# A change to a kernel

A Trainium2 kernel in raw Bass. Each change is traced through the code before it is run; then its result is given, and at the end why.

## The inputs

From the reference program:

~~~python
kernel_name = 'mk_gnn_preln_d4_gnn_r16_af5de2'
~~~

The reference program's inputs, by name, type and shape:

~~~text
x: float32 [3125, 512]
src: int32 [53125]
dst: int32 [53125]
edge_weight: float32 [53125]
L0_gnn_W: float32 [512, 512]
L1_gnn_W: float32 [512, 512]
L1_gnn_b: float32 [512]
L2_gnn_W1: float32 [512, 512]
L2_gnn_b1: float32 [512]
L2_gnn_W2: float32 [512, 512]
L2_gnn_b2: float32 [512]
L3_gnn_Ws: float32 [8, 512, 64]
L3_gnn_Wb: float32 [8, 64]
L3_gnn_a_w: float32 [8, 128]
L3_gnn_a_b: float32 [8]
~~~

## The kernel

This version passes the check below. Parts that the changes do not touch are left out, as marked.

~~~python
import numpy as np
import concourse.bass as bass
from concourse import mybir
from contextlib import ExitStack
F32 = mybir.dt.float32
# ... lines 6 to 11 stand in the diff
class Order:
    def __init__(self, sem):
        self.sem, self.n = sem, 0
    def mark(self, instruction):
        instruction.then_inc(self.sem, 1)
        self.n += 1
def build(nc, x_in, src_in, dst_in, w_in, W0_in, W1_in, b1_in, G1_in, g1_in, G2_in, g2_in,
          Ws_in, Wb_in, aw_in, ab_in, out):
    N, D = x_in.shape
    E = src_in.shape[0]
    H, _, DP = Ws_in.shape
    TN = 125
    TILES = N // TN
    CE = 128
    CHUNKS = -(-E // CE)
    STEPS = CHUNKS + TILES - 1
    RB = 4
    RS = STEPS // RB
    KB = D // 128
    EC = 4
    EP = CHUNKS // EC
    EROW = EC * CE
    RING = 12
    SELS = 8
    AHEAD = 4
    SCALE_AHEAD = 2
    SB = 4
    SGROUPS = STEPS // SB
    NAGG = 4
# ... lines 41 to 46 left out
    US = (NG - PG) * UG
    NSG = NG - PG
    PAIRS = UG // 2
    TC = 20
    TCS = STEPS // TC
    TP = 7
# ... lines 53 to 58 stand in the diff
    ZERO_FIRST = 8
    PLACES_AT = 10
    TABLES_AT = 12
# ... lines 62 to 68 stand in the diff
    assert STEPS % SB == 0 and SELS % SB == 0 and STEPS % SELS == 0
    assert KB * D == 2 * H * CE and NG * UG == STEPS and STEPS % TC == 0 and TC * 3 * H <= 512 and US % 2 == 0 and US // 2 <= 128
    assert TILES * TN == N and RB * RS == STEPS and EP * EC == CHUNKS and KB * 128 == D and H * DP == D
    assert NSG * PAIRS * TP >= STEPS
    ctx = ExitStack()
    with ctx:
        def sb(name, shape, dt=F32):
            return ctx.enter_context(nc.sbuf_tensor(name, shape, dt))
        def signal(name):
# ... lines 78 to 84 stand in the diff
        x = sb("x", [128, TILES, D])
        acc = sb("acc", [128, TILES, D])
        ring = sb("ring", [CE, RING, D])
        big = sb("big", [128, 5632])
        stage = sb("stage", [128, 5 * D])
        sel = sb("sel", [CE, SELS, TN])
        wh = sb("wh", [128, KB, D], F32R)
        wl = sb("wl", [128, KB, D], F32R)
        hTh = sb("hTh", [128, 2, KB, TN], F32R)
        hTl = sb("hTl", [128, 2, KB, TN], F32R)
        ident = sb("ident", [128, 128])
        node_iota = sb("node_iota", [128, TN])
        ones = sb("ones", [128, 128])
        eps = sb("eps", [128, 1])
        src_t = sb("src_t", [CE, STEPS], I32)
        dl_t = sb("dl_t", [CE, STEPS])
        w_t = sb("w_t", [CE, STEPS])
        tile_row = sb("tile_row", [1, STEPS], I32)
        dstf = sb("dstf", [RS, RB, CE])
        masked = sb("masked", [RS, RB, CE])
        dis = sb("dis", [TN, TILES])
# ... lines 106 to 108 left out
        bias_bc = sb("bias_bc", [TN, D])
        wa = sb("wa", [128, KB, 2 * H])
        u_all = sb("u_all", [TN, TILES, H])
        src_tile = sb("src_tile", [CE, US])
        place = sb("place", [128, 2])
        sc_bias = sb("sc_bias", [TN, 2 * H])
        ab_bc = sb("ab_bc", [TN, H])
# ... lines 116 to 140 stand in the diff
            return stage[0:TN, (2 + n % 3) * D:(3 + n % 3) * D]
        raw_w = stage[:, 0:KB * D].rearrange("p (k d) -> p k d", k=KB)
        raw_w0 = flat_ring[:, 7 * D:11 * D].rearrange("p (k d) -> p k d", k=KB)
        b2_bc = stage[0:TN, 4 * D:5 * D]
        ed = flat_ring[0:EP, 0:3 * D].bitcast(I32).rearrange("p (c a e) -> p c a e", c=EC, a=3)
        edf = flat_ring[0:EP, 0:3 * D].rearrange("p (c a e) -> p c a e", c=EC, a=3)
        dst_f = flat_ring[0:EP, 3 * D:4 * D]
        dst_junk = flat_ring[0:EP, 4 * D:5 * D]
        step_rows = [flat_ring[0:RS, (3 + b) * D:(3 + b) * D + 3 * CE] for b in range(RB)]
        rsf = big[0:RS, 0:RB * 2 * CE].rearrange("p (b a e) -> p b a e", b=RB, a=2)
        dst_rows = big[0:RS, RB * 2 * CE:RB * 2 * CE + RB * CE // 2].bitcast(BF16).rearrange("p (b e) -> p b e", b=RB)
        hot = big[:, 0:TILES * STEPS // 2].bitcast(BF16).rearrange("p (t i) -> p t i", t=TILES)
# ... lines 153 to 156 left out
        keep, nlast, pf, pb_ = (big[0:RS, n * FW:(n + 1) * FW].rearrange("p (b e) -> p b e", b=RB) for n in range(4))
        row8 = stage[0:H, 0:4 * (STEPS + 2)].rearrange("p (a i) -> p a i", a=4)
        r8x = stage[0:H, 4 * (STEPS + 2):4 * (STEPS + 2) + STEPS]
        raw2 = flat_ring[:, 0:KB * D].rearrange("p (k d) -> p k d", k=KB)
        raw3 = flat_ring[:, KB * D:2 * KB * D].rearrange("p (k d) -> p k d", k=KB)
        raw3h = flat_ring[:, KB * D:2 * KB * D].rearrange("p (k h j) -> p k h j", k=KB, h=H)
# ... lines 163 to 193 left out
        v_own, a_own, g_own = signal("v_own"), signal("a_own"), signal("g_own")
        setup = signal("setup")
        consts = signal("consts")
# ... lines 197 to 206 left out
        tables = signal("tables")
# ... lines 208 to 210 left out
        w_in_sb = signal("w_in_sb")
        b_in_sb = signal("b_in_sb")
        w_hi, w_lo = signal("w_hi"), signal("w_lo")
        w_turned = signal("w_turned")
        ln_mv, ln_std, ln_bias, ln_h = (signal(f"ln_{n}") for n in ("mv", "std", "bias", "h"))
# ... lines 216 to 221 stand in the diff
        deg_turned, deg_rows = signal("deg_turned"), signal("deg_rows")
        deg_hot = signal("deg_hot")
        deg_place = signal("deg_place")
        deg_sum = signal("deg_sum")
        deg, root, dis_ok = signal("deg"), signal("root"), signal("dis_ok")
        got = [signal(f"got{n}") for n in range(RING)]
        sel_ok = signal("sel_ok")
        stepped = signal("stepped")
# ... lines 230 to 260 left out
        def table_value(n):
            return 16 * (n // 3 + 1)
# ... lines 263 to 282 left out
        def vector_program():
            own = Order(v_own)
            def ln_stats(g, t):
                V.wait_ge(x_new if g >= TILES else x_in_sb[t // XQ], g - TILES + 1 if g >= TILES else 16)
                own.mark(V.bn_stats(stats[:, g % 4, :], x[0:TN, t, :]))
                V.wait_ge(v_own, own.n)
                if g >= 4:
                    V.wait_ge(ln_h, g - 3)
                V.bn_aggr(mv[:, g % 4, :], stats[:, g % 4, :]).then_inc(ln_mv, 1)
            def ln_scale(g):
# ... lines 293 to 295 left out
                V.wait_ge(v_own, own.n)
                V.tensor_scalar(out=rstd[:, q, 1:2], in0=mv[:, q, 0:1], scalar1=-1.0,
                                scalar2=rstd[:, q, 0:1], op0=ALU.mult, op1=ALU.mult).then_inc(ln_bias, 1)
            def split_low(of, raw):
                for k in range(KB):
                    V.wait_ge(w_hi, KB * of + k + 1)
                    V.tensor_tensor(wl[:, k, :], raw[:, k, :], wh[:, k, :].bitcast(F32), ALU.subtract).then_inc(w_lo, 1)
            def rows_low(g, relu=False):
# ... lines 304 to 307 left out
                if relu:
                    V.scalar_tensor_tensor(out=low, in0=b, scalar=0.0, in1=high, op0=ALU.max,
                                           op1=ALU.subtract).then_inc(pj_lo, 1)
                else:
                    V.tensor_tensor(low, b, high, ALU.subtract).then_inc(pj_lo, 1)
            def aggregate(layer, beside, scale=None):
                first = STEPS * layer
                for i in range(STEPS + AHEAD):
                    j = i - AHEAD
                    n = first + i
                    if i < STEPS and layer == 0:
                        if i >= SELS:
                            V.wait_ge(stepped, i - SELS + 1)
                        V.tensor_scalar(out=sel[:, i % SELS, :], in0=node_iota[:, :], scalar1=dl_t[:, i:i + 1],
# ... lines 322 to 329 stand in the diff
                        continue
                    t = step_tile(V, "v", j)
                    V.wait_ge(stepped, first + j + 1)
                    if first + j:
                        V.wait_ge(added, first + j)
                    part = acc[0:TN, bass.ds(t, 1), :].rearrange("p a d -> p (a d)")
                    V.tensor_tensor(part, part, bank[(first + j) % NAGG][0:TN, :], ALU.add).then_inc(added, 1)
                    next(beside, None)
                for _ in beside:
                    pass
            for a, value in ((0, 0), (1, FAR), (2, 0)):
# ... lines 341 to 353 stand in the diff
                V.wait_ge(v_own, own.n)
                for t in range(1, TILES):
                    if t > 1:
                        V.wait_ge(counted, t - 1)
                    V.tensor_scalar(out=dst_junk, in0=dst_f, scalar1=float(t * TN), scalar2=None, op0=ALU.is_lt,
                                    op1=ALU.add, accum_out=cnt[:, t - 1:t]).then_inc(counted, 1)
                    if t % 2 == 0:
                        yield
                own.mark(V.tensor_scalar(out=lim[:, :], in0=step_f[:, :], scalar1=1.0, scalar2=float(CE),
                                         op0=ALU.add, op1=ALU.mult))
                V.wait_ge(below, 1)
                own.mark(V.tensor_tensor(thr[:, :], bank[0][:, 0:TILES - 1], tile_f[:, :], ALU.add))
                for b in range(RB):
                    V.wait_ge(v_own, own.n)
                    own.mark(V.tensor_scalar(out=thr_junk[:, :], in0=thr[0:RS, :], scalar1=lim[:, b:b + 1], scalar2=None,
                                             op0=ALU.is_lt, op1=ALU.add, accum_out=tstep[:, b:b + 1]))
                V.wait_ge(v_own, own.n)
                V.tensor_scalar(out=tn_step[:, :], in0=tstep[:, :], scalar1=float(TN), scalar2=None,
                                op0=ALU.mult).then_inc(step_no, 1)
                V.tensor_tensor(gstep[:, :], step_f[:, :], tstep[:, :], ALU.subtract).then_inc(step_no, 1)
# ... lines 374 to 377 left out
                for b in range(RB):
                    ri = step_rows[b].bitcast(I32)
                    own.mark(V.tensor_copy(rsf[:, b, 0, :], ri[:, 0:CE]))
                    own.mark(V.tensor_scalar(out=rsf[:, b, 1, :], in0=ri[:, CE:2 * CE], scalar1=tn_step[:, b:b + 1],
                                             scalar2=None, op0=ALU.subtract))
                    own.mark(V.tensor_copy(dstf[:, b, :], ri[:, CE:2 * CE]))
                V.wait_ge(v_own, own.n)
                V.tensor_copy(dst_rows, rsf[:, :, 1, :]).then_inc(rows_ready, 1)
                yield
# ... lines 387 to 395 stand in the diff
                                                in1=masked[:, :, :], op0=ALU.is_lt, op1=ALU.mult))
                V.wait_ge(v_own, own.n)
                own.mark(V.tensor_scalar(out=masked[:, :, :], in0=masked[:, :, :], scalar1=-1.0,
                                         scalar2=BIG, op0=ALU.add, op1=ALU.mult))
# ... lines 400 to 411 left out
            def degrees():
                own.mark(V.tensor_scalar(out=srcm, in0=dl_t[:, :], scalar1=0.0, scalar2=None, op0=ALU.is_ge))
                V.wait_ge(v_own, own.n)
                own.mark(V.scalar_tensor_tensor(out=srcm, in0=dl_t[:, :], scalar=float(TN), in1=srcm, op0=ALU.is_lt,
                                                op1=ALU.mult))
                V.wait_ge(v_own, own.n)
                own.mark(V.tensor_scalar(out=srcm, in0=srcm, scalar1=-1.0, scalar2=-float(N), op0=ALU.add, op1=ALU.mult))
                yield
                V.wait_ge(v_own, own.n)
                own.mark(V.tensor_tensor(srcm, srcm, src_t[:, :], ALU.add))
                yield
                V.wait_ge(v_own, own.n)
                own.mark(V.tensor_scalar(out=s_hi, in0=srcm, scalar1=float(TN), scalar2=None, op0=ALU.is_ge))
                for t in range(2, TILES + 1):
                    yield
                    V.wait_ge(v_own, own.n)
# ... lines 428 to 430 left out
                V.wait_ge(v_own, own.n)
                V.scalar_tensor_tensor(out=s_lo, in0=s_hi, scalar=float(TN), in1=srcm, op0=ALU.mult,
                                       op1=ALU.subtract).then_inc(deg_lo, 1)
# ... lines 434 to 438 left out
                for t in range(TILES):
                    yield
                    V.tensor_scalar(out=hot[:, t, :], in0=s_hi, scalar1=float(t), scalar2=None,
                                    op0=ALU.is_equal).then_inc(deg_hot, 1)
            def beside_l0():
                work = degrees()
                for j in range(STEPS):
                    next(work, None)
                    if j == DEG_END:
                        V.wait_ge(deg_sum, STEPS)
                        V.tensor_scalar(out=dis[:, :], in0=bank[4][0:TN, 0:TILES], scalar1=1.0, scalar2=None,
                                        op0=ALU.add).then_inc(deg, 1)
# ... lines 451 to 456 stand in the diff
                        V.tensor_tensor(wl[:, k, :], bank[5 + k % 2][:, :], wh[:, k, :].bitcast(F32),
                                        ALU.subtract).then_inc(w_lo, 1)
                    yield
            V.wait_ge(acc_zero, TILES)
            for n in range(TILES - 3, TILES):
                V.wait_ge(table_st[n % 3], table_value(n))
            aggregate(0, beside_l0())
            V.wait_ge(added, STEPS)
            V.wait_ge(w_in_sb, 48)
            for n in range(TILES + 5):
# ... lines 467 to 470 left out
                if t < TILES:
                    V.scalar_tensor_tensor(out=x[0:TN, t, :], in0=acc[0:TN, t, :], scalar=0.0, in1=x[0:TN, t, :],
                                           op0=ALU.max, op1=ALU.add).then_inc(x_new, 1)
                    ln_stats(TILES + t, t)
                t = n - 5
                if 0 <= t < TILES:
                    V.wait_ge(pj_z, TILES + t + 1)
                    if t >= 3:
                        V.wait_ge(scaled1, t - 2)
                    V.tensor_tensor(zbuf(t), bank[6 + (TILES + t) % 2][0:TN, :], bias_bc[:, :], ALU.add).then_inc(pj_out, 1)
# ... lines 481 to 483 left out
            def beside_l1():
                for j in range(STEPS):
                    if j in G1_AT:
                        k = G1_AT.index(j)
                        V.wait_ge(w_hi, 2 * KB + k + 1)
                        V.tensor_tensor(wl[:, k, :], raw_w[:, k, :], wh[:, k, :].bitcast(F32), ALU.subtract).then_inc(w_lo, 1)
                    yield
            for n in range(2 * TILES - 3, 2 * TILES):
                V.wait_ge(table_st[n % 3], table_value(n))
            aggregate(1, beside_l1())
            for n in range(TILES + 3):
# ... lines 495 to 498 left out
                if 0 <= t < TILES:
                    V.wait_ge(relu2, t + 1)
                    V.tensor_tensor(x[0:TN, t, :], x[0:TN, t, :], hbuf(t), ALU.add).then_inc(x_new, 1)
# ... lines 502 to 506 left out
            def beside_l2():
# ... lines 508 to 513 left out
                V.wait_ge(v_own, own.n)
# ... lines 515 to 517 left out
                V.wait_ge(v_own, own.n)
                V.tensor_copy(edge8[:, :, 0, :], dstf[:, :, 0:1].to_broadcast([RS, RB, H])).then_inc(fl_edge, 1)
# ... lines 520 to 561 left out
            def score_weights():
# ... lines 563 to 566 left out
                for s in range(2):
                    for k in range(KB + 1):
# ... lines 569 to 573 left out
                        to = wa[:, k, s * H:(s + 1) * H] if k < KB else sc_bias[:, s * H:(s + 1) * H]
# ... lines 575 to 612 left out
            for n in range(3):
                rests = (t_all[:, :, :], u_all[:, :, :]) if n == 0 else rem
                to = (t3[:, :, n, :], u3[:, n, :, :])
# ... lines 616 to 649 left out
            def target_sum(c):
                V.wait_ge(te_mm, (c + 1) * TC)
                V.tensor_reduce(te[:, c * TC:(c + 1) * TC, :],
                                bank[c % 2][:, 0:TC * 3 * H].rearrange("p (i s h) -> p i h s", s=3, h=H),
                                axis=AX.X, op=ALU.add).then_inc(te_sum, 1)
# ... lines 655 to 748 left out
            for b in range(RB):
                for lane, flag in enumerate((pf, pb_)):
                    V.wait_ge(v_own, own.n)
# ... lines 752 to 754 left out
                V.wait_ge(v_own, own.n)
                V.tensor_tensor(ex[:, b, :, :], zr[:, b, :, :], fr[:, b, :, :], ALU.subtract).then_inc(below_max, 1)
            def scale_low_heads(i):
# ... lines 758 to 760 left out
                V.wait_ge(got[n % RING], got_value(n))
                V.tensor_tensor(slot[:, 0:hv, :], slot[:, 0:hv, :], exps[:, i, 0:hv, None].to_broadcast([CE, hv, DP]),
                                ALU.mult).then_inc(sc_v, 1)
# ... lines 764 to 766 left out
            V.wait_ge(stepped, 4 * STEPS)
            own.mark(V.tensor_scalar(out=rden, in0=denominators, scalar1=0.5, scalar2=None, op0=ALU.max))
            V.wait_ge(v_own, own.n)
            V.wait_ge(added, 4 * STEPS)
            V.reciprocal(rden, rden).then_inc(rden_ok, 1)
            V.wait_ge(rden_ok, 1)
            by_act = 0
            for q in range(5):
                block = range(q * XQ, (q + 1) * XQ)
                for t in block:
                    if divider(t) != "V":
                        continue
                    for h in range(H):
                        at = slice(h * DP, (h + 1) * DP)
                        last = V.scalar_tensor_tensor(out=x[0:TN, t, at], in0=acc[0:TN, t, at], scalar=rden[:, t, h:h + 1],
                                                      in1=x[0:TN, t, at], op0=ALU.mult, op1=ALU.add)
                    last.then_inc(fin_v, 1)
                for t in block:
# ... lines 785 to 788 left out
                    V.tensor_tensor(x[0:TN, t, :], x[0:TN, t, :], acc[0:TN, t, :], ALU.add).then_inc(fin_v, 1)
        def scalar_program():
# ... lines 791 to 795 left out
            def ln_relu(g, t, to):
                q = g % 4
                A.wait_ge(ln_bias, g + 1)
                A.activation(to, x[0:TN, t, :], ACT.Relu, bias=rstd[:, q, 1:2], scale=rstd[:, q, 0:1]).then_inc(ln_h, 1)
            def split_high(of, raw):
                for k in range(KB):
                    A.copy(wh[:, k, :], raw[:, k, :]).then_inc(w_hi, 1)
            def rows_high(g, relu=False):
                A.wait_ge(pj_tr, g + 1)
                if g >= 2:
                    A.wait_ge(pj_z, g - 1)
                A.activation(hTh[:, g % 2, :, :].rearrange("p k n -> p (k n)"), bank[4 + g % 2][:, 0:KB * TN],
                             ACT.Relu if relu else ACT.Copy).then_inc(pj_hi, 1)
            A.dma_start(x[0:TN, 0:XQ, :], x_in[0:XQ * TN, :].rearrange("(t p) d -> p t d", p=TN)).then_inc(x_in_sb[0], 16)
# ... lines 810 to 816 stand in the diff
                    rows_high(t)
                t = n - 1
                if 0 <= t < TILES:
                    A.wait_ge(x_in_sb[t // XQ], 16)
                    if t >= 2:
                        A.wait_ge(pj_tr, t - 1)
                    ln_relu(t, t, hbuf(t))
# ... lines 824 to 827 left out
                if 0 <= t < TILES:
                    A.wait_ge(pj_z, t + 1)
                    if t >= 3:
                        A.wait_ge(table_st[t % 3], table_value(t - 3))
                    A.copy(zbuf(t), bank[6 + t % 2][0:TN, :]).then_inc(pj_out, 1)
            for n in range(TILES - 3, TILES):
                A.wait_ge(table_st[n % 3], table_value(n))
            A.wait_ge(deg_hot, TILES)
            for i in range(STEPS):
                q = i % 4
                own.mark(A.activation(lo_abs[:, q, 0:TN], node_iota[:, :], ACT.Abs, bias=s_lo[:, i:i + 1]))
                A.wait_ge(a_own, own.n)
                if i >= 4:
                    A.wait_ge(deg_sum, i - 3)
                A.activation(lo_hot[:, q, 0:TN], lo_abs[:, q, 0:TN], ACT.Relu, bias=ones[:, 0:1], scale=-1.0).then_inc(deg_place, 1)
            A.wait_ge(deg, 1)
            A.activation(dis[:, :], dis[:, :], ACT.Sqrt).then_inc(root, 1)
# ... lines 845 to 851 stand in the diff
                    rows_high(TILES + t)
                t = n - 1
                if 0 <= t < TILES:
                    A.wait_ge(x_new, t + 1)
                    A.wait_ge(pj_tr, TILES + t - 1)
                    ln_relu(TILES + t, t, hbuf(TILES + t))
# ... lines 858 to 861 left out
                if 0 <= t < TILES:
                    A.wait_ge(pj_out, TILES + t + 1)
                    A.activation(acc[0:TN, t, :], zbuf(t), ACT.Copy, scale=dis[:, t:t + 1]).then_inc(scaled1, 1)
            A.wait_ge(w_in_sb, 64)
            split_high(2, raw_w)
            A.wait_ge(added, 2 * STEPS)
            for n in range(TILES + 3):
                t = n - 2
                if 0 <= t < TILES:
                    ln_root(2 * TILES + t)
                t = n
# ... lines 873 to 879 stand in the diff
                    ln_relu(2 * TILES + t, t, acc[0:TN, t, :])
            A.wait_ge(flags, 1)
            for t in range(TILES):
                rows_high(2 * TILES + t)
# ... lines 884 to 887 left out
            for n in range(TILES + 9):
# ... lines 889 to 895 left out
                if 0 <= t < TILES:
                    A.wait_ge(s_tr, t + 1)
                    A.copy(acc[:, t, 0:KB * TN], bank[2 + t % 2][:, 0:KB * TN]).then_inc(s_rows, 1)
# ... lines 899 to 904 left out
            A.wait_ge(w_in_sb, 192)
            split_high(4, raw3)
            for t in range(TILES):
# ... lines 908 to 910 left out
                A.copy(hTh[:, t % 2, :, :].rearrange("p k n -> p (k n)"), acc[:, t, 0:KB * TN]).then_inc(pj_hi, 1)
            for n in range(4 * TILES - 3, 4 * TILES):
                A.wait_ge(table_st[n % 3], table_value(n))
            A.wait_ge(cont_ok, 2)
            A.wait_ge(pj_z, 5 * TILES)
            for b in range(RB):
                for back, flag in enumerate((cont, cont_back)):
                    A.copy(repeated(b, back).rearrange("p (h e) -> p h e", e=CE),
                           flag[:, b, None, :].to_broadcast([RS, H // 2, CE])).then_inc(cont_rep, 1)
# ... lines 920 to 932 left out
            for i in range(STEPS):
                n = 3 * STEPS + i
                slot = ring[:, n % RING, :].rearrange("p (h j) -> p h j", h=H)
                A.wait_ge(got[n % RING], got_value(n))
                for h in range(HV_ALL - (i % 4 == 0), H):
                    last = A.activation(slot[:, h, :], slot[:, h, :], ACT.Copy, scale=exps[:, i, h:h + 1])
                last.then_inc(sc_a, 1)
            A.wait_ge(rden_ok, 1)
            for t in range(TILES):
                if divider(t) == "A":
                    for h in range(H):
                        at = slice(h * DP, (h + 1) * DP)
                        last = A.activation(acc[0:TN, t, at], acc[0:TN, t, at], ACT.Copy, scale=rden[:, t, h:h + 1])
                    last.then_inc(fin_a, 1)
        def tensor_program():
            def turn_rows(g, rows_ap):
                for k in range(KB):
                    last = P.transpose(bank[4 + g % 2][:, k * TN:(k + 1) * TN], rows_ap[:, k * 128:(k + 1) * 128], ident[0:TN, 0:TN])
                last.then_inc(pj_tr, 1)
            def project(g):
                q = g % 2
                P.wait_ge(pj_lo, g + 1)
                last = None
                for k in range(KB):
                    for n, (a, b) in enumerate(((hTh, wh), (hTh, wl), (hTl, wh))):
                        last = P.matmul(bank[6 + q][0:TN, :], a[:, q, k, :], b[:, k, :], start=(k == 0 and n == 0),
                                        stop=(k == KB - 1 and n == 2))
                last.then_inc(pj_z, 1)
            def aggregate(layer, beside, ready=None, also=None):
                first = STEPS * layer
                for j in range(STEPS):
                    n = first + j
                    if ready is None:
                        P.wait_ge(got[n % RING], got_value(n))
                    else:
                        ready(j)
# ... lines 969 to 981 stand in the diff
                if 0 <= t < TILES:
                    if t >= 2:
                        P.wait_ge(pj_out, t - 1)
                    project(t)
                t = n - 2
                if 0 <= t < TILES:
                    P.wait_ge(ln_h, t + 1)
                    if t >= 2:
                        P.wait_ge(pj_lo, t - 1)
                    turn_rows(t, hbuf(t))
                if n == TABLES_AT:
                    P.wait_ge(counted, TILES - 1)
                    P.matmul(bank[0][:, 0:TILES - 1], ones[0:EP, :], cnt[:, :], start=True, stop=True).then_inc(below, 1)
                if n == TABLES_AT + 2:
                    P.wait_ge(rows_ready, 1)
                    for b in range(RB):
                        for a in range(3):
                            piece = step_rows[b][:, 2 * CE:3 * CE] if a == 2 else rsf[:, b, a, :]
                            P.transpose(bank[a][:, b * RS:(b + 1) * RS], piece, ident[0:RS, 0:RS])
                        last = P.transpose(bank[3][0:1, b * RS:(b + 1) * RS], tstep[:, b:b + 1], ident[0:RS, 0:RS])
                    last.then_inc(rows_turned, 1)
            counted_steps = [0]
            def beside_l0(j):
                if j == SRC_ROWS_AT:
                    P.wait_ge(deg_lo, 1)
                    for k in range(2):
                        half = slice(STEPS - US + k * US // 2, STEPS - US + (k + 1) * US // 2)
                        last = P.transpose(bank[5][0:US // 2, k * CE:(k + 1) * CE], s_lo[:, half], ident[:, :])
                    last.then_inc(deg_turned, 1)
                while counted_steps[0] < min(STEPS, 3 * max(0, j - DEG_FROM) // 2):
                    i = counted_steps[0]
                    if i == 0:
                        P.wait_ge(deg_hot, TILES)
                    P.wait_ge(deg_place, i + 1)
# ... lines 1016 to 1021 stand in the diff
                    if k >= 2:
                        P.wait_ge(w_lo, KB + k - 1)
# ... lines 1024 to 1030 stand in the diff
                t = n - 4
                if 0 <= t < TILES:
                    P.wait_ge(pj_out, TILES + t - 1)
                    project(TILES + t)
                t = n - 2
                if 0 <= t < TILES:
                    P.wait_ge(ln_h, TILES + t + 1)
                    P.wait_ge(pj_lo, TILES + t - 1)
                    turn_rows(TILES + t, hbuf(TILES + t))
            aggregate(1, lambda j: None)
            def beside_l2(j):
                for e, at in enumerate(FLAG_AT):
                    if j == at:
# ... lines 1044 to 1047 left out
                        if 8 <= e < 16:
                            P.transpose(bank[4][0:RS, 0:H], row8[:, 2, 1 + s + b * RS:1 + s + (b + 1) * RS],
                                        ident[0:H, 0:H]).then_inc(fl_turned, 1)
                        else:
                            P.transpose(bank[4][0:H, 0:RS], edge8[:, b, s, :], ident[0:RS, 0:RS]).then_inc(fl_turned, 1)
# ... lines 1053 to 1066 left out
            for n in range(TILES + 9):
# ... lines 1068 to 1081 left out
                if 0 <= t < TILES:
                    P.wait_ge(ln_h, 3 * TILES + t + 1)
                    if t >= 2:
                        P.wait_ge(s_rows, t - 1)
                    for k in range(KB):
                        last = P.transpose(bank[2 + t % 2][:, k * TN:(k + 1) * TN], acc[0:TN, t, k * 128:(k + 1) * 128],
                                           ident[0:TN, 0:TN])
                    last.then_inc(s_tr, 1)
                t = n - 8
                if 0 <= t < TILES:
# ... lines 1092 to 1094 left out
                    for k in range(KB):
                        last = P.matmul(bank[t % 2][0:TN, 0:2 * H], rows_T(t)[:, k, :], wa[:, k, :], start=(k == 0), stop=(k == KB - 1))
# ... lines 1097 to 1116 left out
            def source_product(n):
# ... lines 1118 to 1121 left out
                for i in range(2):
                    j = 2 * (n % PAIRS) + i
                    for part in range(3):
                        last = P.matmul(bank[2 + n % 4][:, i * TH:(i + 1) * TH], sp_hot[k % 3][:, j * CE:(j + 1) * CE],
                                        u3[:, part, :, :].rearrange("p t h -> p (t h)"), start=(part == 0), stop=(part == 2))
                last.then_inc(u_mm, 1)
            def edge_scores(b):
# ... lines 1129 to 1134 left out
                for half in range(2):
# ... lines 1136 to 1138 left out
                    for j in range(4):
                        to = bank[6 + half][0:RS, j * CE:(j + 1) * CE]
                        P.matmul(to, ue[:, b * RS:(b + 1) * RS, h0 + j], ident[:, :], start=True, stop=False)
                        last = P.matmul(to, te[:, b * RS:(b + 1) * RS, h0 + j], ident[:, :], start=False, stop=True)
                    last.then_inc(sc_mm, 1)
# ... lines 1144 to 1152 left out
            for lane in range(2):
                for b in range(RB):
                    last = P.transpose(bank[lane][0:H, b * RS:(b + 1) * RS], edge8[:, b, lane, :], ident[0:RS, 0:RS])
                last.then_inc(end_turned, 1)
            for lane in range(2):
                P.wait_ge(carry, lane + 1)
                for b in range(RB):
                    last = P.transpose(bank[2 + lane][0:RS, b * H:(b + 1) * H], carried[lane][:, b * RS:(b + 1) * RS], ident[0:H, 0:H])
                last.then_inc(carry_turned, 1)
            for b in range(RB):
                P.wait_ge(exped, b + 1)
                for half in range(2):
                    if b:
                        P.wait_ge(alpha_ok, 2 * b + half - 1)
                    for j in range(4):
                        last = P.transpose(bank[6 + half][:, j * RS:(j + 1) * RS], ex[:, b, half * 4 + j, :], ident[0:RS, 0:RS])
                    last.then_inc(ex_turned, 1)
# ... lines 1170 to 1179 left out
        def gpsimd_program():
            own = Order(g_own)
            def gather(layer):
                for i in range(STEPS):
                    n = STEPS * layer + i
                    if n >= RING:
                        G.wait_ge(stepped, n - RING + 1)
                    G.indirect_dma_start(
                        out=ring[:, n % RING, :], out_offset=None, in_=table[layer][:, :],
                        in_offset=bass.IndirectOffsetOnAxis(ap=src_t[:, i:i + 1], axis=0)).then_inc(got[n % RING], 16)
            G.memset(ident[:, :], 0.0).then_inc(setup, 1)
            G.wait_ge(setup, 1)
            G.affine_select(out=ident[:, :], in_=ident[:, :], compare_op=ALU.not_equal, fill=1.0, base=0,
                            pattern=[[-1, 128]], channel_multiplier=1).then_inc(setup, 1)
            G.iota(iota_i[:, :], pattern=[[1, TN]], base=0, channel_multiplier=0).then_inc(setup, 1)
            G.iota(step_i[:, :], pattern=[[RS, RB]], base=0, channel_multiplier=1).then_inc(setup, 1)
            G.iota(place_i[:, :], pattern=[[0, 1]], base=0, channel_multiplier=1).then_inc(setup, 1)
            G.iota(tile_i[:, :], pattern=[[CE, TILES - 1]], base=CE, channel_multiplier=0).then_inc(setup, 1)
            for t in range(TILES):
                if t == ZERO_FIRST:
                    G.wait_ge(step_no, 2)
                    G.wait_ge(rows_out, 16)
                    for b in range(RB):
                        G.indirect_dma_start(
                            out=step_rows[b].bitcast(I32), out_offset=None, in_=edge_rows[:, :],
# ... lines 1205 to 1213 stand in the diff
            G.wait_ge(flags, 1)
            for q in range(2):
                G.wait_ge(u_st[q], 16 * len(range(q, TILES, 2)))
            for i in range(PG * UG):
                G.indirect_dma_start(
                    out=ue[:, i, :], out_offset=None, in_=score_table[:, :],
                    in_offset=bass.IndirectOffsetOnAxis(ap=src_t[:, i:i + 1], axis=0)).then_inc(got_u[i // RS], 16)
            G.wait_ge(carry, 2)
            for t in range(2 * RB * BT, TILES):
                G.memset(acc[0:TN, t, :], 0.0).then_inc(cleared, 1)
            for b in range(RB):
                G.wait_ge(below_max, b + 1)
                for k in range(BT):
                    G.memset(acc[0:TN, b * BT + k, :], 0.0).then_inc(cleared, 1)
                    G.memset(acc[0:TN, (RB + b) * BT + k, :], 0.0).then_inc(cleared, 1)
            G.wait_ge(ex_turned, 2 * RB)
            for n in range(4 * TILES - 3, 4 * TILES):
                G.wait_ge(table_st[n % 3], table_value(n))
            gather(3)
            G.wait_ge(rden_ok, 1)
            for t in range(TILES):
                if divider(t) == "G":
                    heads = acc[0:TN, t, :].rearrange("p (h j) -> p h j", h=H)
                    own.mark(G.tensor_tensor(heads, heads, rden[:, t, :, None].to_broadcast([TN, H, DP]), ALU.mult))
                    G.wait_ge(g_own, own.n)
                    G.tensor_tensor(x[0:TN, t, :], x[0:TN, t, :], acc[0:TN, t, :], ALU.add).then_inc(fin_g, 1)
        def sync_program():
            def store_rows(n, rows_ap):
                layer, t = divmod(n, TILES)
                S.dma_start(table[layer][t * TN:(t + 1) * TN, :], rows_ap).then_inc(table_st[n % 3], 16)
# ... lines 1244 to 1259 left out
            for t in range(TILES):
# ... lines 1261 to 1264 left out
                store_rows(t, zbuf(t))
            S.wait_ge(deg_rows, 1)
            S.dma_start(src_places.rearrange("(k p) e -> p k e", k=2), src_rows.rearrange("p (k e) -> p k e", k=2)).then_inc(src_pl_out, 16)
            S.wait_ge(dis_ok, 1)
            S.wait_ge(src_pl_out, 16)
# ... lines 1270 to 1277 stand in the diff
            S.wait_ge(w_lo, 3 * KB)
# ... lines 1279 to 1286 stand in the diff
                S.dma_start(raw3h[:, k, :, :], Ws_in[:, k * 128:(k + 1) * 128, :].rearrange("h p j -> p h j")).then_inc(w_in_sb, 16)
            for s in range(2):
                S.dma_start(aw_bc[:, s, :, :], aw_in[:, s * DP:(s + 1) * DP].rearrange("(a h) j -> a h j", a=1)
                            .to_broadcast([128, H, DP])).then_inc(w_in_sb, 16)
            S.dma_start(wb_bc, Wb_in.rearrange("(a h) j -> a (h j)", a=1).to_broadcast([TN, D])).then_inc(w_in_sb, 16)
            S.dma_start(ab_bc[:, :], ab_in.rearrange("(a h) -> a h", a=1).to_broadcast([TN, H])).then_inc(w_in_sb, 16)
# ... lines 1293 to 1295 left out
            for t in range(TILES):
                S.wait_ge(pj_out, 3 * TILES + t + 1)
                store_rows(3 * TILES + t, zbuf(3 * TILES + t))
            def load_dst(k):
                if k >= 2:
                    S.wait_ge(dp_ok, k - 1)
                S.dma_start(dp[k % 2], dst_places[k * UG:(k + 1) * UG, :].rearrange("(a i) e -> a (i e)", a=1)
                            .to_broadcast([TN, GW])).then_inc(dp_in[k % 2], 16)
            def load_src(k):
                if k >= 2:
                    S.wait_ge(sp_ok, k - 1)
                S.dma_start(sp[k % 2], src_places[k * UG:(k + 1) * UG, :].rearrange("(a i) e -> a (i e)", a=1)
                            .to_broadcast([TN, GW])).then_inc(sp_in[k % 2], 16)
# ... lines 1309 to 1352 left out
~~~

## The check

Each version is built for the chip and then run in the instruction-level simulator with its race detector on. The run must end, and the outputs must be finite and agree with the reference within bounds. A version can fail by a data race, a semaphore race, a deadlock, NaN or inf, wrong values, a read of memory that it has not written, or a refusal by the build. The simulator fills memory that was never written with NaN and refuses most reads of bytes that still belong to an earlier tile. The race detector takes semaphore waits and drains, with what follows from them, as order. Queue order serves between TensorE's matmuls and transposes, except in the row-tile case below; on another engine it does not order a compute instruction's write after an earlier compute instruction's read, whatever the distance. It also counts as data races, when nothing orders them, two engines on one PSUM bank and 32-partition quadrant, reads included; two matmuls from different row tiles of one tiling mode into one bank and quadrant; and two Pool instructions in which different Q7 cores both read or both write the same 16 partitions, the cores being counted from each operand's start partition. A wait on an engine's compute instruction covers its earlier compute instructions. Most reads of SBUF or PSUM bytes last written under another tensor's name are refused, padding included.

## Change 1, to the kernel above

~~~diff
--- before.py
+++ after.py
@@ -6,6 +6,7 @@
 I32 = mybir.dt.int32
 F32R = mybir.dt.float32r
 BF16 = mybir.dt.bfloat16
+F16 = mybir.dt.float16
 ALU = mybir.AluOpType
 ACT = mybir.ActivationFunctionType
 AX = mybir.AxisListType
@@ -53,6 +54,9 @@
     TH = TILES * H
     SCORES_AFTER = {7: 0, 17: 1, 21: 2}
     SLOPE = 0.2
+    HALVES = (1, 2)
+    TOP = 2.0 ** 14
+    LEAST = 2.0 ** -60
     XQ = TILES // 5
     LOADED = 8
     HV_ALL = H // 2
@@ -62,7 +66,8 @@
     SRC_ROWS_AT = 27
     DEG_FROM = 54
     DEG_END = DEG_FROM + 2 * STEPS // 3 + 2
-    W1_AT = [DEG_END + 12 + 2 * k for k in range(4)]
+    BOUND_AT = DEG_END + 10
+    W1_AT = [BOUND_AT + 10 + 2 * k for k in range(4)]
     G1_AT = [14 + 2 * k for k in range(4)]
     FLAG_AT = [76 + e for e in range(8)] + [85 + e for e in range(8)] + [103 + e for e in range(8)]
     FW = RB * CE
@@ -78,7 +83,8 @@
             return ctx.enter_context(nc.semaphore(name))
         V, A, P, G, S = nc.vector, nc.scalar, nc.tensor, nc.gpsimd, nc.sync
         edge_rows = nc.dram_tensor("edge_rows", (CHUNKS, 3 * CE), I32, kind="Internal").ap()
-        table = [nc.dram_tensor(f"table{n}", (N, D), F32, kind="Internal").ap() for n in range(4)]
+        table = [nc.dram_tensor(f"table{n}", (N, 2 * D) if n in HALVES else (N, D), F16 if n in HALVES else F32,
+                                kind="Internal").ap() for n in range(4)]
         dst_places = nc.dram_tensor("dst_places", (STEPS, CE), BF16, kind="Internal").ap()
         src_places = nc.dram_tensor("src_places", (US, CE), BF16, kind="Internal").ap()
         score_table = nc.dram_tensor("score_table", (N, H), F32, kind="Internal").ap()
@@ -116,25 +122,33 @@
         t_all = sb("t_all", [TN, TILES, H])
         edge8 = sb("edge8", [RS, RB, 2, H])
         back8 = sb("back8", [RS, RB, 2, H])
-        iota_i = sb("iota_i", [128, TN], I32)
+        iota_i = big[:, 2000:2000 + TN].bitcast(I32)
         step_i = sb("step_i", [RS, RB], I32)
         step_f = sb("step_f", [RS, RB])
         place_i = sb("place_i", [128, 1], I32)
         tile_i = sb("tile_i", [128, TILES - 1], I32)
         tile_f = sb("tile_f", [128, TILES - 1])
-        cnt = sb("cnt", [EP, TILES - 1])
-        thr = sb("thr", [128, TILES - 1])
+        cnt = big[0:EP, 2200:2200 + TILES - 1]
+        thr = big[:, 2300:2300 + TILES - 1]
         lim = sb("lim", [RS, RB])
         tstep = sb("tstep", [RS, RB])
         tn_step = sb("tn_step", [RS, RB])
         gstep = sb("gstep", [RS, RB], I32)
-        thr_junk = sb("thr_junk", [RS, TILES - 1])
+        thr_junk = big[0:RS, 2400:2400 + TILES - 1]
+        iota16 = sb("iota16", [128, TN], F16)
+        dl16 = sb("dl16", [CE, STEPS], F16)
+        dis_down = sb("dis_down", [TN, TILES])
+        w1_max = sb("w1_max", [128, KB + 4])
         zero = sb("zero", [RS, CE])
         flags8 = sb("flags8", [H, 2, STEPS])
         bank = [ctx.enter_context(nc.psum_tensor(f"bank{n}", [128, 512], F32)) for n in range(8)]
         flat_ring = ring[:, :, :].rearrange("p a b -> p (a b)")
         flat_acc = acc[:, :, :].rearrange("p a b -> p (a b)")
         flat_sel = sel[:, :, :].rearrange("p a b -> p (a b)")
+        sel16 = flat_sel[:, 0:SELS * TN // 2].bitcast(F16).rearrange("p (a b) -> p a b", b=TN)
+        ring16 = flat_ring.bitcast(F16).rearrange("p (a b) -> p a b", b=2 * D)
+        def halves(n):
+            return ring16[0:TN, n % 3, :]
         def hbuf(n):
             return stage[0:TN, n % 2 * D:(n % 2 + 1) * D]
         def zbuf(n):
@@ -216,6 +230,8 @@
         x_new = signal("x_new")
         pj_tr, pj_hi, pj_lo, pj_z, pj_out = (signal(f"pj_{n}") for n in ("tr", "hi", "lo", "z", "out"))
         scaled1 = signal("scaled1")
+        halved = signal("halved")
+        w1_big, w1_big_turned, w1_bound, w1_bound_all = (signal(f"w1_{n}") for n in ("big", "big_turned", "bound", "bound_all"))
         relu2 = signal("relu2")
         table_st = [signal(f"table_st{n}") for n in range(3)]
         deg_lo = signal("deg_lo")
@@ -322,8 +338,9 @@
                                         scalar2=w_t[:, i:i + 1], op0=ALU.is_equal, op1=ALU.mult).then_inc(sel_ok, 1)
                     elif i < STEPS and i % SB == 0:
                         V.wait_ge(stepped, n + SB - SELS)
-                        V.tensor_tensor(sel[:, n % SELS:n % SELS + SB, :], node_iota[:, None, :].to_broadcast([CE, SB, TN]),
-                                        dl_t[:, i:i + SB, None].to_broadcast([CE, SB, TN]), ALU.is_equal).then_inc(sel_ok, 1)
+                        to, of, at = (sel16, iota16, dl16) if layer in HALVES else (sel, node_iota, dl_t)
+                        V.tensor_tensor(to[:, n % SELS:n % SELS + SB, :], of[:, None, :].to_broadcast([CE, SB, TN]),
+                                        at[:, i:i + SB, None].to_broadcast([CE, SB, TN]), ALU.is_equal).then_inc(sel_ok, 1)
                     if scale is not None and 0 <= i - SCALE_AHEAD < STEPS:
                         scale(i - SCALE_AHEAD)
                     if j < 0:
@@ -341,13 +358,14 @@
                 V.memset(ed[:, :, a, :], value).then_inc(pads, 1)
             V.wait_ge(setup, 6)
             V.tensor_copy(node_iota[:, :], iota_i[:, :]).then_inc(consts, 1)
+            V.tensor_copy(iota16[:, :], iota_i[:, :]).then_inc(consts, 1)
             V.tensor_copy(step_f[:, :], step_i[:, :]).then_inc(consts, 1)
             V.tensor_copy(tile_f[:, :], tile_i[:, :]).then_inc(consts, 1)
             V.tensor_copy(place[:, 0:1], place_i[:, :]).then_inc(consts, 1)
             V.tensor_scalar(out=place[:, 1:2], in0=place_i[:, :], scalar1=-1.0, scalar2=None, op0=ALU.mult).then_inc(consts, 1)
             V.memset(ones[:, :], 1.0).then_inc(consts, 1)
             V.memset(eps[:, :], EPS).then_inc(consts, 1)
-            V.wait_ge(consts, 7)
+            V.wait_ge(consts, 8)
             def step_tables():
                 V.wait_ge(edges_in, 16 * EDGE_DMAS)
                 own.mark(V.tensor_copy(dst_f.rearrange("p (c e) -> p c e", c=EC), ed[:, :, 1, :]))
@@ -387,9 +405,10 @@
                 V.wait_ge(rows_turned, 1)
                 V.tensor_copy(src_t[:, :], bank[0][:, 0:STEPS]).then_inc(tables, 1)
                 V.tensor_copy(dl_t[:, :], bank[1][:, 0:STEPS]).then_inc(tables, 1)
+                V.tensor_copy(dl16[:, :], bank[1][:, 0:STEPS]).then_inc(tables, 1)
                 V.tensor_copy(w_t[:, :], bank[2][:, 0:STEPS]).then_inc(tables, 1)
                 V.tensor_copy(tile_row[:, :], bank[3][0:1, 0:STEPS]).then_inc(tables, 1)
-                V.wait_ge(tables, 4)
+                V.wait_ge(tables, 5)
                 own.mark(V.tensor_scalar(out=masked[:, :, :], in0=rsf[:, :, 1, :], scalar1=0.0, scalar2=None, op0=ALU.is_ge))
                 V.wait_ge(v_own, own.n)
                 own.mark(V.scalar_tensor_tensor(out=masked[:, :, :], in0=rsf[:, :, 1, :], scalar=float(TN),
@@ -451,6 +470,37 @@
                     if j == DEG_END + 1:
                         V.wait_ge(root, 1)
                         V.reciprocal(dis[:, :], dis[:, :]).then_inc(dis_ok, 1)
+                    if BOUND_AT <= j < BOUND_AT + KB:
+                        k = j - BOUND_AT
+                        V.wait_ge(w_in_sb, 48)
+                        own.mark(V.tensor_reduce(w1_max[:, k:k + 1], raw_w[:, k, :], axis=AX.X, op=ALU.max,
+                                                 apply_absolute_value=True))
+                    if j == BOUND_AT + KB:
+                        V.wait_ge(v_own, own.n)
+                        own.mark(V.tensor_reduce(w1_max[0:TN, KB + 1:KB + 2], bias_bc[:, :], axis=AX.X, op=ALU.max,
+                                                 apply_absolute_value=True))
+                        V.tensor_reduce(w1_max[:, KB:KB + 1], w1_max[:, 0:KB], axis=AX.X, op=ALU.max).then_inc(w1_big, 1)
+                    if j == BOUND_AT + KB + 1:
+                        V.wait_ge(w1_big_turned, 1)
+                        V.tensor_reduce(w1_max[0:1, KB + 2:KB + 3], bank[5][0:1, 0:128], axis=AX.X, op=ALU.max).then_inc(w1_bound, 1)
+                    if j == BOUND_AT + KB + 2:
+                        bound, up, down = w1_max[0:TN, KB:KB + 1], w1_max[0:TN, KB + 2:KB + 3], w1_max[0:TN, KB + 3:KB + 4]
+                        V.wait_ge(w1_bound_all, 1)
+                        V.wait_ge(v_own, own.n)
+                        own.mark(V.scalar_tensor_tensor(out=bound, in0=bank[5][0:TN, 0:1], scalar=float(D), in1=w1_max[0:TN, KB + 1:KB + 2],
+                                                        op0=ALU.mult, op1=ALU.add))
+                        V.wait_ge(v_own, own.n)
+                        own.mark(V.tensor_scalar(out=bound, in0=bound, scalar1=LEAST, scalar2=None, op0=ALU.max))
+                        V.wait_ge(v_own, own.n)
+                        own.mark(V.tensor_scalar(out=bound.bitcast(I32), in0=bound.bitcast(I32), scalar1=0x7F800000, scalar2=None,
+                                                 op0=ALU.bitwise_and))
+                        V.wait_ge(v_own, own.n)
+                        own.mark(V.tensor_scalar(out=down, in0=bound, scalar1=1.0 / TOP, scalar2=None, op0=ALU.mult))
+                        V.wait_ge(v_own, own.n)
+                        own.mark(V.reciprocal(up, down))
+                        own.mark(V.tensor_scalar(out=dis_down[:, :], in0=dis[:, :], scalar1=down, scalar2=None, op0=ALU.mult))
+                        V.wait_ge(v_own, own.n)
+                        V.tensor_scalar(out=dis[:, :], in0=dis[:, :], scalar1=up, scalar2=None, op0=ALU.mult).then_inc(dis_ok, 1)
                     if j in W1_AT:
                         k = W1_AT.index(j)
                         V.wait_ge(w_hi, KB + k + 1)
@@ -810,7 +860,7 @@
             A.dma_start(raw_w0, W0_in.rearrange("(k p) d -> p k d", p=128)).then_inc(w_in_sb, 16)
             A.wait_ge(w_in_sb, 16)
             split_high(0, raw_w0)
-            A.wait_ge(consts, 7)
+            A.wait_ge(consts, 8)
             for n in range(TILES + 5):
                 t = n - 3
                 if 0 <= t < TILES:
@@ -845,7 +895,7 @@
             for k in range(KB):
                 A.wait_ge(w_turned, k + 1)
                 A.copy(wh[:, k, :], bank[5 + k % 2][:, :]).then_inc(w_hi, 1)
-            A.wait_ge(dis_ok, 1)
+            A.wait_ge(dis_ok, 2)
             for n in range(TILES + 5):
                 t = n - 3
                 if 0 <= t < TILES:
@@ -873,7 +923,7 @@
                 if t < TILES:
                     if t >= 2:
                         A.wait_ge(x_new, TILES + t - 1)
-                    A.activation(hbuf(t), acc[0:TN, t, :], ACT.Relu, scale=dis[:, t:t + 1]).then_inc(relu2, 1)
+                    A.activation(hbuf(t), acc[0:TN, t, :], ACT.Relu, scale=dis_down[:, t:t + 1]).then_inc(relu2, 1)
                 t = n - 3
                 if 0 <= t < TILES:
                     A.wait_ge(x_new, TILES + t + 1)
@@ -969,13 +1019,18 @@
                     P.wait_ge(sel_ok, sel_value(layer, j))
                     if n >= NAGG:
                         P.wait_ge(added, n - NAGG + 1)
-                    last = P.matmul(bank[n % NAGG][0:TN, :], sel[:, n % SELS, :], ring[:, n % RING, :], start=True, stop=True)
+                    to = bank[n % NAGG][0:TN, :]
+                    if layer in HALVES:
+                        P.matmul(to, sel16[:, n % SELS, :], ring16[:, n % RING, 0:D], start=True, stop=False)
+                        last = P.matmul(to, sel16[:, n % SELS, :], ring16[:, n % RING, D:2 * D], start=False, stop=True)
+                    else:
+                        last = P.matmul(to, sel[:, n % SELS, :], ring[:, n % RING, :], start=True, stop=True)
                     if also is not None:
                         last = also(j, sel[:, n % SELS, :])
                     last.then_inc(stepped, 1)
                     beside(j)
             P.wait_ge(setup, 6)
-            P.wait_ge(consts, 7)
+            P.wait_ge(consts, 8)
             P.wait_ge(w_lo, KB)
             for n in range(TILES + 5):
                 t = n - 4
@@ -1016,6 +1071,12 @@
                     P.matmul(bank[4][0:TN, 0:TILES], lo_hot[:, i % 4, 0:TN], hot[:, :, i],
                              start=(i == 0), stop=(i == STEPS - 1)).then_inc(deg_sum, 1)
                     counted_steps[0] += 1
+                if j == BOUND_AT + KB:
+                    P.wait_ge(w1_big, 1)
+                    P.transpose(bank[5][0:1, 0:128], w1_max[:, KB:KB + 1], ident[:, :]).then_inc(w1_big_turned, 1)
+                if j == BOUND_AT + KB + 1:
+                    P.wait_ge(w1_bound, 1)
+                    P.matmul(bank[5][:, 0:1], ones[0:1, :], w1_max[0:1, KB + 2:KB + 3], start=True, stop=True).then_inc(w1_bound_all, 1)
                 if j + 1 in W1_AT:
                     k = W1_AT.index(j + 1)
                     P.wait_ge(w_in_sb, 48)
@@ -1024,7 +1085,7 @@
                     for m in range(KB):
                         last = P.transpose(bank[5 + k % 2][:, m * 128:(m + 1) * 128], raw_w[:, m, k * 128:(k + 1) * 128], ident[:, :])
                     last.then_inc(w_turned, 1)
-            P.wait_ge(tables, 4)
+            P.wait_ge(tables, 5)
             aggregate(0, beside_l0)
             P.wait_ge(w_lo, 2 * KB)
             for n in range(TILES + 5):
@@ -1205,9 +1266,22 @@
                             in_offset=bass.IndirectOffsetOnAxis(ap=gstep[:, b:b + 1], axis=0)).then_inc(rows_in, 16)
                 G.wait_ge(pj_lo, t + 1)
                 G.memset(acc[0:TN, t, :], 0.0).then_inc(acc_zero, 1)
-            G.wait_ge(tables, 4)
+            G.wait_ge(tables, 5)
             G.wait_ge(rows_turned, 1)
             for layer in range(3):
+                if layer in HALVES:
+                    G.wait_ge(stepped, STEPS * layer)
+                    for t in range(TILES):
+                        n = TILES * layer + t
+                        if layer == 1:
+                            G.wait_ge(scaled1, t + 1)
+                        else:
+                            G.wait_ge(ln_h, n + 1)
+                        if t >= 3:
+                            G.wait_ge(table_st[n % 3], table_value(n - 3))
+                        own.mark(G.tensor_copy(halves(n)[:, 0:D], acc[0:TN, t, :]))
+                        G.wait_ge(g_own, own.n)
+                        G.tensor_tensor(halves(n)[:, D:2 * D], acc[0:TN, t, :], halves(n)[:, 0:D], ALU.subtract).then_inc(halved, 1)
                 for n in range(TILES * layer + TILES - 3, TILES * (layer + 1)):
                     G.wait_ge(table_st[n % 3], table_value(n))
                 gather(layer)
@@ -1270,8 +1344,8 @@
             S.dma_start(raw_w, W1_in.rearrange("(k p) d -> p k d", p=128)).then_inc(w_in_sb, 16)
             S.dma_start(bias_bc[:, :], b1_in.rearrange("(a d) -> a d", a=1).to_broadcast([TN, D])).then_inc(w_in_sb, 16)
             for t in range(TILES):
-                S.wait_ge(scaled1, t + 1)
-                store_rows(TILES + t, acc[0:TN, t, :])
+                S.wait_ge(halved, t + 1)
+                store_rows(TILES + t, halves(TILES + t))
             S.wait_ge(pj_lo, 2 * TILES)
             S.wait_ge(pj_z, 2 * TILES)
             S.dma_start(raw_w, G1_in.rearrange("(k p) d -> p k d", p=128)).then_inc(w_in_sb, 16)
@@ -1279,8 +1353,8 @@
             S.dma_start(bias_bc[:, :], g1_in.rearrange("(a d) -> a d", a=1).to_broadcast([TN, D])).then_inc(b_in_sb, 16)
             S.dma_start(b2_bc, g2_in.rearrange("(a d) -> a d", a=1).to_broadcast([TN, D])).then_inc(b_in_sb, 16)
             for t in range(TILES):
-                S.wait_ge(ln_h, 2 * TILES + t + 1)
-                store_rows(2 * TILES + t, acc[0:TN, t, :])
+                S.wait_ge(halved, TILES + t + 1)
+                store_rows(2 * TILES + t, halves(2 * TILES + t))
             S.wait_ge(stepped, 3 * STEPS)
             S.dma_start(raw2, G2_in.rearrange("(k p) d -> p k d", p=128)).then_inc(b_in_sb, 16)
             for k in range(KB):
~~~

### Trace

1. The diff, in order.
- Adds `F16`; adds `HALVES = (1, 2)`, `TOP`, `LEAST`, `BOUND_AT`; moves `W1_AT` later.
- `table[1]`, `table[2]` become (N, 2*D) F16; the others stay (N, D) F32.
- `iota_i`, `cnt`, `thr`, `thr_junk` become views of `big` at 2000 to 2400 plus widths. New: `iota16`, `dl16`, `dis_down`, `w1_max`. `sel16` and `ring16` are F16 views of `sel` and `ring`; `halves(n)` is a row of `ring16`.
- New semaphores `halved`, `w1_big`, `w1_big_turned`, `w1_bound`, `w1_bound_all`.
- Vector: F16 selection in layers 1 and 2, two extra copies (`consts` 8, `tables` 5), a bound chain on `w1_max` and bank 5, a second `dis_ok`.
- Scalar: waits `consts` 8 and `dis_ok` 2; relu scaled by `dis_down`.
- Tensor: two F16 matmuls per step in layers 1 and 2; a transpose and a matmul into bank 5.
- Pool: splits `acc` into F16 high and low parts before gathers 1 and 2.
- Sync: stores `halves(...)` on `halved` instead of `acc` rows.

2. Sizes. `KB * D == 2 * H * CE` with eight heads (`half * 4 + j`) gives D = 512, KB = 4. STEPS is 416 + 25 - 1 = 440, but lines 41 to 46 and 106 to 108 are left out. The new tensors add 250 + 2*STEPS + 4*TILES + 32 bytes and four old ones leave, so growth is small; the total cannot be formed.

3. Views in `big`. Does `iota_i` (2000 to 2124) meet `rsf` (0 to 1023) or `dst_rows` (1024 to 1279)? No. `cnt`, `thr` and `thr_junk` start at 2200, 2300 and 2400, and each has TILES-1 columns, clear of one another for the tile counts that fit SBUF. `hot` may reach over them, but it is written in `degrees()`. The `iota_i` reads end at `V.wait_ge(consts, 8)`, the Tensor read of `cnt` ends at `V.wait_ge(below, 1)`, and the `thr` reads end at `V.wait_ge(v_own, own.n)`. All writes carry the name `big`. Lines 153 to 156 and 400 to 411 are left out.

4. Counts. Eight `consts` increments: `node_iota`, `iota16`, `step_f`, `tile_f`, `place` twice, `ones`, `eps`. Five `tables` increments: `src_t`, `dl_t`, `dl16`, `w_t`, `tile_row`. The raised waits agree.

5. Selection ring. `sel16` slot s occupies bytes 250s to 250s+249; an F32 slot occupies 500s to 500s+499. At n = STEPS, Vector waits `stepped` STEPS-4 and writes `sel16` slots 0 to 3, bytes 0 to 999, the F32 slots 0 and 1. The last four layer-0 steps read F32 slots 4 to 7. Can layer 3's F32 slots 0 to 3, bytes 0 to 1999, overwrite `sel16` slots 4 to 7 in use? Vector's layer-2 aggregate ends with `V.wait_ge(stepped, first + j + 1)` at j = STEPS-1, so every read is finished.

6. Bound chain. At j = BOUND_AT to +3 Vector reduces `raw_w` after `w_in_sb` 48. At +4 it marks `w1_big`; Tensor, whose `stepped` for that j precedes `beside(j)`, waits for it and transposes into bank 5. At +5 Vector waits `w1_big_turned`, reduces and marks `w1_bound`; Tensor then broadcasts into bank 5 column 0. At +6 Vector waits `w1_bound_all`. No cycle arises, since each side has issued what the other needs. Does the W1 transpose at BOUND_AT+9 race Vector's bank-5 read at +6? `W1_AT[0] = BOUND_AT + 10`, so Tensor runs it at j = BOUND_AT+9, after `P.wait_ge(added, n - NAGG + 1)`, that is `added` >= n-3 with n = BOUND_AT+9: Vector has added step BOUND_AT+5.

7. That wait alone covers Vector work before add BOUND_AT+5, while the bank-5 read comes after add BOUND_AT+6. Other order exists: `P.wait_ge(sel_ok, sel_value(layer, j))` for step BOUND_AT+9. In layer 0 `sel[i]` is built in trip i, which handles j = i-4 later in the same trip. Selection BOUND_AT+9 belongs to trip BOUND_AT+9, after add BOUND_AT+4. This does not cover the read either. For k = 0, `if k >= 2` skips the `w_lo` wait. Line 1022 or 1023 is left out or unchanged context; the hunk shows `P.wait_ge(w_in_sb, 48)` and then two hidden lines are those of `k >= 2`. Rows 0 to 124 of bank 5 thus need rechecking of the offset.

8. Correction to the offset: KB = 4, so the last bound block is j = BOUND_AT+KB+2 = BOUND_AT+6, run after add BOUND_AT+6. Add n's increment counts n+1, so `added` >= BOUND_AT+6 means adds up to BOUND_AT+5 are done. The transpose for `W1_AT[0]` is therefore not ordered after the bank-5 read by `added`. It is `j + 1 in W1_AT`, with j = BOUND_AT+9. A slow Vector could leave the read open, so a PSUM race is possible, though only a detector counting every unordered pair on the built order would report it.

9. `dis`. `dis_down` reads `dis` after waits on later Vector marks, which cover the earlier reciprocal. `dis` is rewritten after `V.wait_ge(v_own, own.n)`. Scalar waits `dis_ok` 2. Closed.

10. Pool split. Layer 1: `stepped` >= STEPS proves ring slots 0 to 2 are read and their gathers landed. `scaled1` orders `acc`; the low part waits `g_own`; reuse at t >= 3 waits `table_st`. F16 writes go to SBUF, legal for Pool. Sync waits `halved` t+1. Layer 2 uses `ln_h` n+1 and `halved` TILES+t+1. Closed.

11. Table against store. `store_rows` sends `halves(n)`, F16 [125, 1024], to `table[layer]` rows of F16 [125, 1024]. Types and shapes agree.

12. Table against gather. Does the gather follow the new table? The printed line, in no hunk, is `out=ring[:, n % RING, :], out_offset=None, in_=table[layer][:, :]`. For layer 1 the destination is F32 [128, 512] and the source is F16 [N, 1024]. A row asks for 512 elements at one end and offers 1024 at the other. The bytes agree (2048), but a DMA is described in elements, and the Trainium skill's DMA page says differing source and destination dtypes make a cast, which SWDGE performs. The step-table gather shows the convention: `step_rows[b].bitcast(I32)` matches `edge_rows` in type and width.

13. Consequence. If the mismatched row width is not refused, a cast fills a slot with 512 F32 numbers made from the high parts alone. `ring16[:, n % RING, 0:D]` then reads F32 bit halves as F16. These are finite but meaningless for moderate values, so outputs would be wrong. No reading as an element transfer gives right results.

14. Weighing. The gather fault is certain on every schedule and is met at build time, where operands of 512 and 1024 elements per row are paired. The bank-5 order of step 8 is only possible and comes later. The forecast is a build refusal at the layer-1 gather; the next candidate is wrong values should the pairing be accepted as a cast.

Verdict before the run: the build refuses it (chance of passing: 12 in 100).

### Result

The version failed with a data race.

~~~text
PsumBankConflict: PSUM bank conflict (core 0): DVE READ(bank5) and the earlier PE WRITE(bank5) both use PSUM bank 5, partitions 0-31, and nothing orders them: the earlier instruction is PE instruction #1234 and engine DVE is only synchronized with PE instructions through #1227.
Prior Instruction I-33431 :  PE Matmult out=[dt.float32@bank5_set+384:[[512, 128], [1, 128]]] in=[dt.float32@ident_set:[[128, 128], [1, 128]], dt.float32@stage_set+1536:[[2560, 128], [1, 128]]] start_tensor_calc=True stop_tensor_calc=True is_transpose=True tile_size=(128, 128) tile_position=(0, 0)  update:S[w_turned]++1
Current Instruction I-5347 : DVE TensorScalarPtr wait:S[v_own]>=107 out=[dt.float32@w1_max_set+4:[[8, 125], [1, 1]]] in=[dt.float32@bank5_set:[[512, 125], [1, 1]], 512, dt.float32@w1_max_set+5:[[8, 125], [1, 1]]] op0=AluOpType.mult reverse0=False op1=AluOpType.add reverse1=False apply_transpose=False is_tensor_scalar_addr=False is_scalar_tensor_tensor=True is_tensor_tensor_scan=False negate_second_output=False  update:S[v_own]++1
~~~

## Why change 1 failed

Another version passed the same check. Against the failing version:

~~~diff
--- before.py
+++ after.py
@@ -405,7 +405,8 @@
                 V.wait_ge(rows_turned, 1)
                 V.tensor_copy(src_t[:, :], bank[0][:, 0:STEPS]).then_inc(tables, 1)
                 V.tensor_copy(dl_t[:, :], bank[1][:, 0:STEPS]).then_inc(tables, 1)
-                V.tensor_copy(dl16[:, :], bank[1][:, 0:STEPS]).then_inc(tables, 1)
+                V.tensor_scalar(out=dl16[:, :], in0=bank[1][:, 0:STEPS], scalar1=float(TN), scalar2=None,
+                                op0=ALU.min).then_inc(tables, 1)
                 V.tensor_copy(w_t[:, :], bank[2][:, 0:STEPS]).then_inc(tables, 1)
                 V.tensor_copy(tile_row[:, :], bank[3][0:1, 0:STEPS]).then_inc(tables, 1)
                 V.wait_ge(tables, 5)
@@ -1080,6 +1081,7 @@
                 if j + 1 in W1_AT:
                     k = W1_AT.index(j + 1)
                     P.wait_ge(w_in_sb, 48)
+                    P.wait_ge(dis_ok, 2)
                     if k >= 2:
                         P.wait_ge(w_lo, KB + k - 1)
                     for m in range(KB):
@@ -1246,7 +1248,7 @@
                     if n >= RING:
                         G.wait_ge(stepped, n - RING + 1)
                     G.indirect_dma_start(
-                        out=ring[:, n % RING, :], out_offset=None, in_=table[layer][:, :],
+                        out=(ring16 if layer in HALVES else ring)[:, n % RING, :], out_offset=None, in_=table[layer][:, :],
                         in_offset=bass.IndirectOffsetOnAxis(ap=src_t[:, i:i + 1], axis=0)).then_inc(got[n % RING], 16)
             G.memset(ident[:, :], 0.0).then_inc(setup, 1)
             G.wait_ge(setup, 1)
~~~

The message names the pair. `bank5_set+384` with `stage_set+1536` is the k = 0, m = 3 piece of the W1 transposes, `P.transpose(bank[5 + k % 2][:, m * 128:(m + 1) * 128], ...)`. The reader is `in0=bank[5][0:TN, 0:1]` in Vector's block at BOUND_AT + 6.

TensorE issues those transposes at j = BOUND_AT + 9. Its `added` wait there asks for n - 3 = BOUND_AT + 6, which the add of step BOUND_AT + 5 already meets. Selection BOUND_AT + 9 is built before that same add. The latest bound signal TensorE holds is `w1_bound`, from block BOUND_AT + 5. The `w_lo` wait is skipped for k = 0, and `w_in_sb` concerns the load. Nothing therefore orders the read before the writes.

`P.wait_ge(dis_ok, 2)` cures it: the second `dis_ok` increment ends the chain, and a wait on an engine's compute instruction covers its earlier compute instructions, the bank read included. The other two differences, the clamp on `dl16` and the gather's `ring16` destination, touch no access to bank 5.

The deciding rule comes from the check: two engines on one bank and quadrant must be ordered. A chip is exposed too. The Trainium skill's PSUM page says such an overlap raises `PSUM_COLLISION` and gives colliding reads wrong data. Even without overlap, the m = 0 transpose overwrites column 0, the broadcast bound, if it lands first.

The trace in hindsight. Steps 6 to 8 reached the fault, and step 14 threw it away. Step 8 wrote "not ordered after the bank-5 read by `added`", then called the race "possible" and held that only "a detector counting every unordered pair" would report it; step 14 made that "only possible". The stated check is such a detector, so an unordered pair in bank 5 was enough.

Step 7 was also wrong that lines hid the answer: the hunk prints `if j + 1 in W1_AT:` and the `w_in_sb` wait, and the kernel listing prints the `k >= 2` wait. Its claim that `added` covers work only before add BOUND_AT + 5 is one add short; it covers that add, as step 6 had it.

Steps 12 and 14 held a build refusal of `out=ring[:, n % RING, :]` against the F16 table to be certain, from a convention seen at another gather and no printed rule. The build accepted the kernel and the simulator reached the conflict. Whether that pairing gives wrong values is not run; the passing version no longer has it.

To carry over. When a change adds a Vector read of a PSUM bank that later TensorE writes reuse, find the wait that puts those writes after the read by counting the increments. If none does, forecast the race, because the check needs only the missing order.
